# A change to a kernel

A Trainium2 kernel in raw Bass. Each change is traced through the code before it is run; then its result is given, and at the end why.

## The inputs

From the reference program:

~~~python
kernel_name = 'mk_prb_d2_jaxref_r4_50a30c'
~~~

The reference program's inputs, by name, type and shape:

~~~text
L0_attn_x: float32 [1, 4096, 256]
L0_attn_w_qkv: float32 [768, 256]
L0_attn_w_out: float32 [256, 256]
L0_attn_b_out: float32 [256]
L0_attn_proj: float32 [8, 32, 128]
L0_ffn_weight: float32 [256, 256]
L0_ffn_bias: float32 [256]
L1_attn_Wq: float32 [256, 256]
L1_attn_bq: float32 [256]
L1_attn_Wk: float32 [256, 256]
L1_attn_bk: float32 [256]
L1_attn_Wv: float32 [256, 256]
L1_attn_bv: float32 [256]
L1_attn_Wo: float32 [256, 256]
L1_attn_bo: float32 [256]
L1_attn_W1: float32 [256, 1024]
L1_attn_b1: float32 [1024]
L1_attn_W2: float32 [1024, 256]
L1_attn_b2: float32 [256]
L1_attn_g1: float32 [256]
L1_attn_beta1: float32 [256]
L1_attn_g2: float32 [256]
L1_attn_beta2: float32 [256]
L1_ffn_Wfc_s: float32 [256, 1024]
L1_ffn_bfc_s: float32 [1024]
L1_ffn_Wproj_s: float32 [1024, 256]
L1_ffn_bproj_s: float32 [256]
L1_ffn_Wr: float32 [256, 8]
L1_ffn_Wfc: float32 [8, 256, 1024]
L1_ffn_bfc: float32 [8, 1024]
L1_ffn_Wproj: float32 [8, 1024, 256]
L1_ffn_bproj: float32 [8, 256]
~~~

## The kernel

This version passes the check below. Parts that the changes do not touch are left out, as marked.

~~~python
from contextlib import ExitStack
import concourse.bass as bass
from concourse import mybir
f32 = mybir.dt.float32
bf16 = mybir.dt.bfloat16
u32 = mybir.dt.uint32
ALU = mybir.AluOpType
ACT = mybir.ActivationFunctionType
AX = mybir.AxisListType
P = 128
N_TOK = 4096
D = 256
DC = D // P
BLK = 512
NB = N_TOK // BLK
TPB = BLK // P
# ... lines 17 to 22 left out
HG = 4
NG = H1 // HG
# ... lines 25 to 30 left out
HID = 1024
HC = HID // P
NE = 8
NT = N_TOK // P
TOPK = 2
ET = 256
# ... lines 37 to 39 left out
EBUF = 3
def semaphores(nc, ctx, phase, names):
    return {n: ctx.enter_context(nc.semaphore(f"{phase}_{n}")) for n in names.split()}
# ... lines 43 to 52 left out
def wait_alone(eng, sem, value, spare):
    eng.wait_ge(sem, value)
    eng.sem_inc(spare, 1)
# ... lines 56 to 60 left out
BANKS = 4
STEPS_LN, STEPS_FP6 = 2 * TPB, 9
# ... lines 63 to 69 stand in the diff
        S = semaphores(nc, ctx, "f", "x_load x2_load tab_load wq_load pj_load wr_load w_load ident_ok consts pchain zero_ok "
                 "p_fill p_drain x_fill x_drain f_fill f_drain w_fill w_drain b_fill b_drain g_fill g_drain c_fill c_drain "
                 "wd_fill wd_drain chain0 chain1 chain2 chainf chainw rstd0_in rstd0_out rstd1_in rstd1_out rstd2_out pool1 "
                 "xn_ready xd_ready feat xb_ready den_ready xn1_ready z_ready rot_ready hi_ready r1_ready mid_ready lo_ready "
                 "wq_ready turned bias_ok store_t store_p store_v store_r store_x store_z spare")
        ident = sb("ident", [P, P])
        winmask = sb("winmask", [P, P])
        ones32 = sb("ones32", [P, HD0])
        mhalf = sb("mhalf", [P, TPB])
# ... lines 79 to 85 stand in the diff
        wdT = sb("wdT", [P, DC, D])
        wqk = sb("wqk", [P, DC, 2 * D])
# ... lines 88 to 91 left out
        bqk = sb("bqk", [P, 4])
        g1c = sb("g1c", [P, DC])
# ... lines 94 to 105 stand in the diff
        ER = 4
        E = sb("E", [P, ER, BLK])
        R = sb("R", [P, ER, BLK])
        QP = sb("QP", [P, H0, 2, BLK])
# ... lines 110 to 115 left out
        xn1T = sb("xn1T", [P, DC, BLK])
# ... lines 117 to 134 left out
        F = ctx.enter_context(nc.psum_tensor("f_F", [P, 4, BLK], f32))
        W = ctx.enter_context(nc.psum_tensor("f_W", [P, 2, BLK], f32))
        G = ctx.enter_context(nc.psum_tensor("f_G", [P, 2, BLK], f32))
        NP_, NX, NF, NW, NB_, NC = 2 * DC + 2 + DC, DC, 2 * H0, H0 + 6, 2 * DC, 6
        W_ATT, W_OUT = H0, H0 + 4
        GATE_BANK = 2
# ... lines 141 to 148 left out
        def _(sp):
            def rows(t, i):
                return t[bass.ds(i * BLK, BLK), :].rearrange("(t p) c -> p t c", p=P)
            sp.dma_start(X[:], rows(io["x"], 0)).then_inc(S["x_load"], 16)
            sp.dma_start(wqkv[:], io["wqkvT"].rearrange("(c p) n -> p c n", p=P)).then_inc(S["wq_load"], 16)
            sp.dma_start(projp[:], io["proj"].rearrange("(k j) e f -> (j e) k f", k=DC)).then_inc(S["pj_load"], 16)
            sp.dma_start(wraw[:], io["ffn_w"].rearrange("(o p) n -> p o n", p=P)).then_inc(S["wr_load"], 16)
            for dst, src in (
# ... lines 157 to 164 left out
                (g1c[:], io["g1c"]),
                (be1c[:], io["be1c"]),
# ... lines 167 to 174 stand in the diff
                if it == 1:
                    sp.wait_ge(S["zero_ok"], 1)
                    sp.dma_start(scr["xs"].rearrange("(a p) c -> p a c", p=P),
                                 zero[:].unsqueeze(1).to_broadcast([P, SLOTS // P, D])).then_inc(S["store_z"], 16)
                if it == 2:
                    sp.dma_start(tab[:], io["rope"][:, :, 0:BLK]).then_inc(S["tab_load"], 16)
                if b is not None:
                    sp.wait_ge(S["w_drain"], (b + 1) * NW)
                    sp.dma_start(rows(scr["resid"], b), X2[:]).then_inc(S["store_r"], 16)
# ... lines 184 to 189 left out
                if b is not None:
                    sp.wait_ge(S["xn1_ready"], (b + 1) * TPB)
                    sp.dma_start(rows(scr["xn1"], b), XN1[:]).then_inc(S["store_x"], 16)
# ... lines 193 to 195 left out
                if b is not None:
                    sp.wait_ge(S["b_drain"], b * NB_ + DC)
                    sp.dma_start(scr["xn1T"][:, bass.ds(b * BLK, BLK)].rearrange("(c p) n -> p c n", p=P),
                                 xn1T[:]).then_inc(S["store_t"], 16)
# ... lines 200 to 212 left out
        def _(pool):
# ... lines 214 to 274 left out
        def _(act):
            A = nc.scalar
# ... lines 277 to 367 left out
                wait_alone(dve, c.sem, c.base + c.n, S["spare"])
# ... lines 369 to 491 left out
        def _(pe):
# ... lines 493 to 551 left out
            for it in range(ROUNDS):
# ... lines 553 to 622 left out
                if a is not None:
# ... lines 624 to 632 left out
                    for t in range(TPB):
                        for k in range(DC):
                            last = T.matmul(W[:, t // 2, t % 2 * D:(t % 2 + 1) * D], attT[:, k, t * P:(t + 1) * P],
# ... lines 636 to 638 left out
                if it == 0:
                    pe.wait_ge(S["wq_ready"], 1)
                    for k in range(DC):
                        for o in range(DC):
                            last = T.transpose(F[:, k, o * P:(o + 1) * P], wraw[:, o, k * P:(k + 1) * P], ident[:])
# ... lines 644 to 674 left out
def scratch(nc):
    def dram(name, shape, dt=f32):
        return nc.dram_tensor("scr_" + name, shape, dt).ap()
    return {
# ... lines 679 to 681 left out
        "att": dram("att", (NG, P, N_TOK)),
    }
ROUTE_STEPS = (1, 2, 4, 8, 16)
SHIFTS = 2
HALF = 64
LEADING = HALF // HD1
SIDES = HG // 2
CHUNKS = HG * KT
ABANKS = 7
WIDE = 1
# ... lines 692 to 702 stand in the diff
TURN_CHUNK = PERIOD * TURN_PERIOD + HG + 3
RING = 12
# ... lines 705 to 713 left out
    return HALF * side + HD1 * (len(Q_PART) - LEADING)
def side_rows(side):
# ... lines 716 to 722 stand in the diff
        def pb(name, shape, dt=f32):
            return ctx.enter_context(nc.psum_tensor("a_" + name, shape, dt))
# ... lines 725 to 736 stand in the diff
        MX = [sb(f"MX{j}", [P, SIDES, PAIRS]) for j in range(2)]
        neg = sb("neg", [P, HG * TPB])
        negparts = sb("negparts", [P, SIDES, SHIFTS, HS * TPB], bf16)
# ... lines 740 to 743 left out
        row_load = (S["row_load0"], S["row_load1"])
        row_store = (S["row_store0"], S["row_store1"])
        PS = pb("PS", [P, ABANKS, BLK])
        OT = pb("OT", [P, BLK])
        def score_bank(c):
# ... lines 749 to 754 stand in the diff
        homes = [(XR[0][:].rearrange("p t c -> p (t c)"), TPB * D), (XR[1][:].rearrange("p t c -> p (t c)"), TPB * D),
                 (RT[:], SORT_WORDS)]
        ends = [0] * len(homes)
        def part(*shape):
            size = 1
            for d in shape:
                size *= d
            i = 0
            while ends[i] + size > homes[i][1]:
                i += 1
            v = homes[i][0][:, ends[i]:ends[i] + size]
            ends[i] += size
            return v.rearrange("p (a b) -> p a b", b=shape[1]) if len(shape) == 2 else v
# ... lines 768 to 779 left out
        def _(pool):
# ... lines 781 to 786 left out
            def shifts(n):
                G = nc.gpsimd
# ... lines 789 to 794 left out
                sides = neg[:].rearrange("p (s c) -> p s c", s=SIDES)
# ... lines 796 to 798 left out
            identf = pre["ident"]
# ... lines 800 to 802 left out
                                    base=0, pattern=[[-1, P]], channel_multiplier=1).then_inc(S["pchain"], 1)
            pool.wait_ge(S["pchain"], 2)
# ... lines 805 to 817 stand in the diff
                for t in range(TPB):
                    for k in range(TOPK):
                        pool.wait_ge(S["av_done"], (n + 1) * KT + (t * TOPK + k) * 3)
                        nc.gpsimd.indirect_dma_start(
                            out=scr["xs"], out_offset=bass.IndirectOffsetOnAxis(ap=slot[:, k, i * TPB + t:i * TPB + t + 1], axis=0),
# ... lines 823 to 831 left out
        def _(sp):
            sp.sem_inc(S["att_store"], 17)
# ... lines 834 to 846 left out
            def load_v(G, sem):
                w = HG * 2 * HD1
                sp.dma_start(VG[G % 2][:], scr["va"][:, G * w:(G + 1) * w].rearrange(
                    "(k p) c -> p k c", p=P)).then_inc(sem, 16)
            def load_group(G):
                for r in range(len(Q_PART)):
                    early = S["first"] if G == 0 and r < LEADING else load[G % 2]
                    load_q(G, r, 0, early)
                    load_k(G, r, early)
                for b in range(1, NB):
                    for r in range(len(Q_PART)):
                        load_q(G, r, b, load[G % 2])
# ... lines 859 to 864 stand in the diff
                                 negT[side * rows:(side + 1) * rows, :]).then_inc(S["negmax_load"], 16)
            def store_out(n, G, b):
                sp.wait_ge(S["o_copied"], n + 2)
                sp.dma_start(scr["att"][G, :, bass.ds(b * BLK, BLK)], OS[:]).then_inc(S["att_store"], 16)
            def load_rows(i):
# ... lines 870 to 872 left out
                sp.dma_start(XR[j][:], scr["xn1"][i * BLK:(i + 1) * BLK, :].rearrange(
# ... lines 874 to 879 left out
                if 2 <= n - FIRST_ROWS + 1 < NB:
                    load_rows(n - FIRST_ROWS + 1)
# ... lines 882 to 889 stand in the diff
                if G:
# ... lines 891 to 911 left out
            sp.wait_ge(S["att_store"], NG * NB * 16 + 17)
        @block.tensor
        def _(pe):
            T = nc.tensor
# ... lines 916 to 929 left out
            def score(j, b, c, p, bank=score_bank):
                u, h = c // HG, HEAD_ORDER[c // HG % 2][c % HG]
                half, q = side_rows(h // HS), p * HS + h % HS
                return T.matmul(bank(c), KS[j][half, q, u * P:(u + 1) * P],
                                QS[j][half, bass.ds((b * HG + q) * BLK, BLK)], start=p == 0, stop=p == 1)
            def weigh(n, u):
# ... lines 936 to 939 left out
                for i in range(HG):
                    h = HEAD_ORDER[u % 2][i]
                    w = slice(h * 2 * HD1, (h + 1) * 2 * HD1)
                    last = T.matmul(OT[w, :], VG[j][:, u, w], PT[:, (n * CHUNKS + HG * u + i) % RING, :],
                                    start=u == 0, stop=u == KT - 1)
                last.then_inc(S["av_done"], 1)
            def one_block(G, b, next1, next2):
                n, j = G * NB + b, G % 2
                event = first_event(n)
                for k in range(KT // 2):
# ... lines 950 to 954 left out
                    def part(d, p):
                        if d < HG or more:
                            return score(j, b, c + d, p)
                        return score(*next1, d - HG, p)
# ... lines 959 to 999 left out
                    part(5, 1).then_inc(S["qk_done"], 1)
                    if blk:
                        pe.wait_ge(S["mp_free"], freed[1])
                        side_max(1, 0, *blk, y + 2).then_inc(S["mp_full"], 1)
                        freed[1] = event + 6
                    pe.wait_ge(S["mp_free"], freed[3])
# ... lines 1006 to 1009 left out
                    part(7, 1).then_inc(S["qk_done"], 2)
                    if blk:
                        pe.wait_ge(S["exp_done"], at + 4)
                        pe.wait_ge(S["mp_free"], freed[0])
                        side_max(0, 0, *blk, y + 3)
                        side_max(4, 1, *blk, y + 3).then_inc(S["mp_full"], SIDES)
# ... lines 1016 to 1018 left out
            def last_block(G, b):
                n, j = G * NB + b, G % 2
                pe.wait_ge(S["mp_free"], first_event(n))
# ... lines 1022 to 1029 left out
                        score(j, b, c + 1, 1, last_bank).then_inc(S["qk_done"], 2)
                for u in range(KT):
# ... lines 1032 to 1052 stand in the diff
                score(0, 0, c, 1).then_inc(S["qk_done"], 1)
            for G in range(NG):
                j, last = G % 2, G == NG - 1
# ... lines 1056 to 1061 stand in the diff
                    last_block(G, NB - 1)
                else:
                    one_block(G, NB - 1, (1 - j, 0), (1 - j, 1))
        @block.scalar
        def _(act):
# ... lines 1067 to 1078 left out
            def spread(n, k):
                act.wait_ge(S["negmax_turned"], n + 1)
                if n:
                    act.wait_ge(S["negmax_load"], n * 16 * SIDES)
                nc.scalar.copy(negT[:], negT_ps(k)).then_inc(S["negmaxT_copied"], 1)
            def one_block(n, more):
                for c in range(HG, CHUNKS):
                    if more and c == TURN_CHUNK:
                        spread(n + 1, TURN)
                    exp(n, c)
                if more:
                    for c in range(HG):
                        exp(n + 1, c)
# ... lines 1092 to 1098 stand in the diff
                one_block(n, True)
            one_block(NG * NB - 1, False)
        @block.vector
        def _(dve):
            V = nc.vector
            r = Chain(dve, S["rchain"])
            r.step(V.tensor_reduce(g1s[0], LG[:], AX.X, ALU.max))
            V.tensor_tensor(gt[0], LG[:], bcast(g1s[0], NE), ALU.subtract).then_inc(S["gate_in"], 1)
# ... lines 1107 to 1119 left out
            V.tensor_tensor(both, pick[0], pick[1], ALU.add).then_inc(S["both_ok"], 1)
# ... lines 1121 to 1127 left out
            V.tensor_copy(flat(count), PS[:, 1, 0:NT * NE]).then_inc(S["tables_ok"], 1)
            def sorting():
# ... lines 1130 to 1139 left out
                spare = run[1 - len(ROUTE_STEPS) % 2]
# ... lines 1141 to 1153 left out
                end = tiles[1]
# ... lines 1155 to 1180 left out
            def two_maxima(n, e, bank, x):
                dve.wait_ge(S["mp_full"], e)
                V.tensor_reduce(MX[n % 2][:, :, x], PS[:, bank:bank + SIDES, :], AX.X,
                                ALU.max).then_inc(S["mp_free"], SIDES)
            def maximum(n, e, side, bank, x):
                dve.wait_ge(S["mp_full"], e)
                V.reduce_max(MX[n % 2][:, side, x:x + 1], PS[:, bank, :], AX.X).then_inc(S["mp_free"], 1)
            def shifts_first():
                dve.wait_ge(S["mp_free"], SIDES * PAIRS)
# ... lines 1190 to 1194 left out
            def one_block(n, more1, more2):
                e = first_event(n)
                for k in range(KT // 2):
# ... lines 1198 to 1210 left out
                    if 4 * (k + 1) == PAIRS - LEAD and more1:
                        dve.wait_ge(S["mp_free"], e)
# ... lines 1213 to 1222 stand in the diff
                one_block(n, n + 1 < blocks, n + 2 < blocks)
def routed_experts(nc, io, scr, owner, tt, pre):
    with ExitStack() as ctx:
        def sb(name, shape, dt=f32):
            return ctx.enter_context(nc.sbuf_tensor("e_" + name, shape, dt))
        S = semaphores(nc, ctx, "e", "turned rows_ready up_done hid_ready "
                 "down_done y_ready store0 store1 store2 spare")
        load = (pre["load0"], pre["load1"], pre["load2"])
        store = (S["store0"], S["store1"], S["store2"])
        ident = pre["ident"]
        WF, WP, BF, BP, XS = pre["WF"], pre["WP"], pre["BF"], pre["BP"], pre["XS"]
        xT = [sb(f"xT{j}", [P, DC, ET]) for j in range(EBUF)]
        hT = [sb(f"hT{j}", [P, HC, ET]) for j in range(EBUF)]
        Y = [sb(f"Y{j}", [P, ESUB, D]) for j in range(EBUF)]
        UPB = 4
        UP = ctx.enter_context(nc.psum_tensor("e_up", [P, UPB, BLK], f32))
        DN = ctx.enter_context(nc.psum_tensor("e_dn", [P, ESUB, BLK], f32))
        TP = ctx.enter_context(nc.psum_tensor("e_tp", [P, BLK], f32))
# ... lines 1241 to 1245 left out
        def _(pool):
            def tiles_begun(n):
                pool.wait_ge(S["up_done"], n * HC)
# ... lines 1249 to 1252 left out
        def _(sp):
# ... lines 1254 to 1270 left out
        def _(pe):
            T = nc.tensor
            def turn(j, n):
                pe.wait_ge(S["rows_ready"], n + 1)
                for t in range(ESUB):
                    for k in range(DC):
                        last = T.transpose(TP[:, k * ET + t * P:k * ET + (t + 1) * P], XS[j][:, t, k * P:(k + 1) * P], ident[:])
                last.then_inc(S["turned"], 1)
            def up(j, n, m):
                u = n * HC + m
                pe.wait_ge(S["hid_ready"], u + 1)
                for k in range(DC):
                    last = T.matmul(UP[:, m % UPB, 0:ET], WF[j][:, k, m * P:(m + 1) * P], xT[j][:, k, :],
                                    start=k == 0, stop=k == DC - 1)
                last.then_inc(S["up_done"], 1)
            def down(j, n, m):
                pe.wait_ge(S["hid_ready"], n * HC + m + 1 + UPB)
                for t in range(ESUB):
                    if m == 0:
                        pe.wait_ge(S["y_ready"], n * ESUB + 1)
                    last = T.matmul(DN[:, t, 0:D], hT[j][:, m, t * P:(t + 1) * P], WP[j][:, m, :],
# ... lines 1292 to 1317 left out
        def _(act):
            act.sem_inc(S["hid_ready"], UPB)
            with act.Fori(0, ROUNDS) as g:
                for j in range(EBUF):
                    act.wait_ge(load[j], (g + 1) * LOADS * 16)
                    for m in range(HC):
                        act.wait_ge(S["up_done"], (g * EBUF + j) * HC + m + 1)
                        nc.scalar.activation(hT[j][:, m, :], UP[:, m % UPB, 0:ET], ACT.Gelu_apprx_tanh,
                                             bias=BF[j][:, m:m + 1]).then_inc(S["hid_ready"], 1)
        @block.vector
        def _(dve):
            V = nc.vector
            dve.sem_inc(S["rows_ready"], 1)
            def spread(j, n):
                dve.wait_ge(S["turned"], n + 1)
                V.tensor_copy(xT[j][:].rearrange("p c n -> p (c n)"), TP[:]).then_inc(S["rows_ready"], 1)
            def finish(j, n, g):
                for t in range(ESUB):
# ... lines 1336 to 1338 left out
                    V.tensor_tensor(Y[j][:, t, :], DN[:, t, 0:D], BP[j], ALU.add).then_inc(S["y_ready"], 1)
# ... lines 1340 to 1344 left out
            for j in range(EBUF):
                n = (ROUNDS - 1) * EBUF + j
                if j + 1 < EBUF:
                    spread(j + 1, n + 1)
# ... lines 1349 to 1354 left out
TAIL_W = 12
TAIL_BIG = 5
# ... lines 1357 to 1372 stand in the diff
    tt["be2c"] = sb("be2c", [P, DC])
    tt["bob"] = sb("bob", [P, D])
    tt["b2b"] = sb("b2b", [P, D])
    tt["bpb"] = sb("bpb", [P, D])
    tt["attT"] = sb("attT", [P, DC, BLK])
    for name in ("SUM", "DEN"):
        tt[name] = [sb(f"{name}{j}", [P, DC, BLK]) for j in range(2)]
    for name in ("XN1", "RES"):
        tt[name] = [sb(f"{name}{j}", [P, TPB, D]) for j in range(2)]
    tt["xT"] = [sb(f"xT{j}", [P, DC, BLK]) for j in range(2)]
    return tt
# ... lines 1384 to 1394 left out
def tail_rows(eng, scr, tt, i, ready=lambda k: None):
# ... lines 1396 to 1412 left out
def tail(nc, io, scr, slot, share, tt, pre):
    with ExitStack() as ctx:
        def sb(name, shape, dt=f32):
            return ctx.enter_context(nc.sbuf_tensor("u_" + name, shape, dt))
        S = semaphores(nc, ctx, "u", "pchain chain bias_ok a_filled a_drained w_filled w_drained d_filled d_drained "
                 "rstd_in rstd_out z_ready mixed y_load0 y_load1 out_store")
        y_load = (S["y_load0"], S["y_load1"])
        XN1, RES, xT, attT = tt["XN1"], tt["RES"], tt["xT"], tt["attT"]
        up_w, down_w = (tt["wfs"], tt["w1"]), (tt["wps"], tt["w2"])
# ... lines 1422 to 1432 left out
        HR = 4
        hT = sb("hT", [P, HR, BLK])
# ... lines 1435 to 1438 left out
        A = ctx.enter_context(nc.psum_tensor("u_a", [P, BANKS, BLK], f32))
# ... lines 1440 to 1449 stand in the diff
            def put(i):
# ... lines 1451 to 1453 left out
            for i in range(2, NB):
                put(i - 2)
                tail_rows(sp, scr, tt, i)
# ... lines 1457 to 1460 left out
        def _(pool):
            nc.gpsimd.memset(mhalf[:], -0.5).then_inc(S["pchain"], 1)
            pool.wait_ge(S["pchain"], 1)
            for i in range(NB):
                if i >= 2:
                    pool.wait_ge(S["mixed"], (i - 1) * TPB)
                for t in range(TPB):
                    for k in range(TOPK):
                        n = i * TPB + t
                        nc.gpsimd.indirect_dma_start(
                            out=YG[i % 2][:, t, k, :], out_offset=None, in_=scr["ys"],
                            in_offset=bass.IndirectOffsetOnAxis(ap=slot[:, k, n:n + 1], axis=0)).then_inc(y_load[i % 2], 16)
# ... lines 1473 to 1475 left out
        def _(pe):
            T = nc.tensor
# ... lines 1478 to 1480 left out
            def turn(src, k, use):
                room(use)
                for t in range(TPB):
                    last = T.transpose(A[:, use % BANKS, t * P:(t + 1) * P], src[:, t, k * P:(k + 1) * P], ident[:])
                last.then_inc(S["a_filled"], 1)
# ... lines 1486 to 1489 left out
            def project(i):
                pe.wait_ge(tt["att_ready"], (i + 1) * DC)
                for t in range(TPB):
                    if i and t % 2 == 0:
                        pe.wait_ge(S["w_drained"], 2 * (i - 1) + t // 2 + 1)
                    for k in range(DC):
                        last = T.matmul(W[:, t // 2, t % 2 * D:(t % 2 + 1) * D], attT[:, k, t * P:(t + 1) * P],
                                        tt["wo"][:, k, :], start=k == 0, stop=k == DC - 1)
                    if t % 2:
                        last.then_inc(S["w_filled"], 1)
            def up(i, u):
                m, half, use = u % HC, u // HC, use_up(i, u)
# ... lines 1502 to 1504 left out
                if u == HC:
                    pe.wait_ge(S["a_drained"], use_z(i, DC - 1) + 1)
                src = zT if half else xT[i % 2]
                for k in range(DC):
                    last = T.matmul(A[:, use % BANKS, :], up_w[half][:, k, m * P:(m + 1) * P], src[:, k, :],
                                    start=k == 0, stop=k == DC - 1)
                last.then_inc(S["a_filled"], 1)
            def down(i, u):
# ... lines 1513 to 1535 stand in the diff
            def copy_z(i):
                for k in range(DC):
                    use = use_z(i, k)
                    act.wait_ge(S["a_filled"], use + 1)
                    nc.scalar.activation(zT[:, k, :], A[:, use % BANKS, :], ACT.Identity, bias=tt["be2c"][:, k:k + 1],
# ... lines 1541 to 1548 stand in the diff
                    nc.scalar.activation(hT[:, u % HR, :], A[:, use % BANKS, :], ACT.Relu if u >= HC else ACT.Gelu_apprx_tanh,
                                         bias=(tt["b1c"] if u >= HC else tt["bfs"])[:, m:m + 1]).then_inc(S["a_drained"], 1)
        @block.vector
        def _(dve):
# ... lines 1553 to 1555 left out
            def drain(i):
                j = i % 2
                if i >= 2:
                    dve.wait_ge(S["out_store"], (i - 1) * 16)
                for u in range(2):
                    dve.wait_ge(S["d_filled"], 2 * i + u + 1)
                    V.tensor_tensor(OUT[j][:, 2 * u:2 * u + 2, :], pairs(DN[:, u, :]), RES[j][:, 2 * u:2 * u + 2, :],
                                    ALU.add).then_inc(S["d_drained"], 1)
            dve.wait_ge(tt["w_load"], TAIL_W * 16)
            c.step(V.tensor_tensor(bout[:], tt["b2b"][:], tt["bpb"][:], ALU.add))
            for i in range(NB):
                j = i % 2
                dve.wait_ge(*rows_load(tt, i))
                c.step(V.tensor_tensor(XN1[j][:], XN1[j][:], over(tt["bob"], TPB), ALU.add))
                for u in range(2):
# ... lines 1571 to 1577 stand in the diff
                    c.mark(V.bn_stats(st[:, t, :], Y[:, t, :]))
                dve.wait_ge(S["chain"], c.n)
# ... lines 1580 to 1582 left out
                V.tensor_scalar(ve[:], mv[:, :, 1], EPS, None, ALU.add).then_inc(S["rstd_in"], 1)
                dve.wait_ge(S["rstd_out"], i + 1)
# ... lines 1585 to 1590 stand in the diff
                        attended(dve, V, tt, i + 1, k)
                c.step(V.tensor_tensor(RES[j][:], RES[j][:], Y[:], ALU.add))
                c.step(V.tensor_tensor(RES[j][:], RES[j][:], over(bout, TPB), ALU.add))
                dve.wait_ge(y_load[j], (i // 2 + 1) * TPB * TOPK * 16)
                for k in range(TOPK):
                    for t in range(TPB):
                        ins = V.scalar_tensor_tensor(RES[j][:, t, :], YG[j][:, t, k, :], share[:, k, i * TPB + t:i * TPB + t + 1],
                                                     RES[j][:, t, :], ALU.mult, ALU.add)
# ... lines 1599 to 1601 left out
                            ins.then_inc(S["mixed"], 1)
                    if k == 0:
# ... lines 1604 to 1609 stand in the diff
    pre["K"] = ctx.enter_context(nc.sbuf_tensor("p_K", [P, HG, N_TOK], bf16))
    pre["Q"] = ctx.enter_context(nc.sbuf_tensor("p_Q", [P, NB * HG * BLK], bf16))
    k = pre["K"][:].rearrange("p h n -> p (h n)").bitcast(f32)
    q = pre["Q"][:].bitcast(f32)
    ends = [0, 0]
    def part(mem, i, size):
        a = ends[i]
        ends[i] = a + size
        return mem[:, a:a + size]
# ... lines 1619 to 1627 left out
def fetch_expert(sp, io, scr, owner, pre, j, n):
    load = pre[f"load{j}"]
    e = sp.value_load(owner[0:1, bass.ds(n, 1)], min_val=0, max_val=NE - 1)
    one = bass.ds(e, 1)
    sp.dma_start(pre["XS"][j], scr["xs"][bass.ds(n * ET, ET), :].rearrange("(t p) c -> p t c", p=P)).then_inc(load, 16)
    sp.dma_start(pre["WF"][j], io["Wfc"][one, :, :].rearrange("o (c p) n -> p (o c) n", p=P)).then_inc(load, 16)
    sp.dma_start(pre["BF"][j], io["bfc"][:, one, :].rearrange("p o c -> p (o c)")).then_inc(load, 16)
    sp.dma_start(pre["WP"][j], io["Wproj"][one, :, :].rearrange("o (c p) n -> p (o c) n", p=P)).then_inc(load, 16)
    sp.dma_start(pre["BP"][j], io["bproj"][one, :].rearrange("o n -> (o n)").partition_broadcast(P)).then_inc(load, 16)
def program(nc, io):
    scr = scratch(nc)
    with ExitStack() as ctx:
        share = ctx.enter_context(nc.sbuf_tensor("g_share", [P, TOPK, NT], f32))
# ... lines 1641 to 1651 stand in the diff
    import numpy as np
    import concourse.bacc as bacc
# ... lines 1654 to 1656 left out
    io = {name: nc.dram_tensor(name, a.shape, mybir.dt.from_np(a.dtype), kind="ExternalInput").ap()
          for name, a in arrays.items()}
    io["out"] = nc.dram_tensor("out", (N_TOK, D), f32, kind="ExternalOutput").ap()
# ... lines 1660 to 1662 left out
~~~

## The check

Each version is built for the chip and then run in the instruction-level simulator with its race detector on. The run must end, and the outputs must be finite and agree with the reference within bounds. A version can fail by a data race, a semaphore race, a deadlock, NaN or inf, wrong values, a read of memory that it has not written, or a refusal by the build. The simulator fills memory that was never written with NaN and refuses most reads of bytes that still belong to an earlier tile.

## Change 1, to the kernel above

~~~diff
--- before.py
+++ after.py
@@ -63,7 +63,7 @@
 def at_least(eng, sem, value):
     if not isinstance(value, int) or value > 0:
         eng.wait_ge(sem, value)
-def front(nc, io, scr, LG):
+def front(nc, io, scr, LG, early):
     with ExitStack() as ctx:
         def sb(name, shape, dt=f32):
             return ctx.enter_context(nc.sbuf_tensor("f_" + name, shape, dt))
@@ -79,7 +79,8 @@
         eps4 = sb("eps4", [P, TPB])
         minus4 = sb("minus4", [P, TPB])
         tiny = sb("tiny", [P, 1])
-        wqkv = sb("wqkv", [P, DC, 3 * D])
+        wqkv, X, XN, XD = (early[n] for n in ("wqkv", "X", "XN", "XD"))
+        QT1, QT2, xnT = (early[n] for n in ("QT1", "QT2", "xnT"))
         projp = sb("projp", [P, DC, F0])
         wout = sb("wout", [P, DC, D])
         wraw = sb("wraw", [P, DC, D])
@@ -94,12 +95,6 @@
         be1c = sb("be1c", [P, DC])
         tab = sb("tab", [P, 2, BLK])
         zero = sb("zero", [P, D])
-        X = sb("X", [P, TPB, D])
-        XN = sb("XN", [P, TPB, D])
-        XD = sb("XD", [P, TPB, D])
-        QT1 = sb("QT1", [P, TPB * D])
-        QT2 = sb("QT2", [P, TPB * D])
-        xnT = sb("xnT", [P, DC, BLK])
         xdT = sb("xdT", [P, DC, BLK])
         qkT = sb("qkT", [P, 2 * DC, BLK])
         v0 = sb("v0", [P, 2, TPB, D])
@@ -167,8 +162,26 @@
                 (bvb[:], io["bv"].partition_broadcast(P)),
             ):
                 sp.dma_start(dst, src).then_inc(S["w_load"], 16)
+            def shared_rows(i):
+                n = SHARED[i]
+                sp.wait_ge(S["store_t"], 16 * (n + 1))
+                sp.dma_start(early["xT"][i], scr["xn1T"][:, n * BLK:(n + 1) * BLK].rearrange(
+                    "(c p) n -> p c n", p=P)).then_inc(early["load"], 16)
+            def shared_early():
+                sp.wait_ge(S["xd_ready"], NB)
+                sp.wait_ge(S["p_fill"], NB * NP_)
+                sp.dma_start(early["wfs"], io["Wfc_s"].rearrange("(c p) n -> p c n", p=P)).then_inc(early["load"], 16)
+                sp.dma_start(early["wps"], io["Wproj_s"].rearrange("(c p) n -> p c n", p=P)).then_inc(early["load"], 16)
+                sp.dma_start(early["bias"][:], io["bfc_s"]).then_inc(early["load"], 16)
+                shared_rows(0)
+                shared_rows(1)
             for it in range(ROUNDS):
                 p, a, b, d = blocks(it)
+                if it == NB:
+                    shared_early()
+                if it == NB + 1:
+                    sp.wait_ge(S["x_fill"], NB * NX)
+                    shared_rows(2)
                 if p is not None and p + 1 < NB:
                     sp.wait_ge(S["xn_ready"], (p + 1) * TPB)
                     sp.dma_start(X[:], rows(io["x"], p + 1)).then_inc(S["x_load"], 16)
@@ -692,11 +705,17 @@
 SCORE_BANKS = (4, 0, 5, 4, 2, 6, 3, 5)
 LAST_BANKS = (2, 6, 3, 5, 4, 0, 1)
 HEAD_ORDER = ((0, 2, 3, 1), (0, 2, 1, 3))
-HEAD_BANKS = ((0, 1), (2, 3), (4, 5))
-HEAD_TURN, TURN = 6, 6
+HEAD_BANKS = ((0, 1), (2, 3))
+HEAD_TURN, TURN = 0, 6
 PERIOD = len(SCORE_BANKS)
 PAIRS = HG // 2 * TPB * KB
 LEAD = 12
+SHARED = (1, 2, 3)
+SHARED_UP, SHARED_DOWN = (4, 5), 6
+SHR = 4
+SHARED_UNITS = 4 * HC * len(SHARED) + 2
+SHARED_SORT, SHARED_LOAD = 12, 26
+SHARED_TURN = (SHARED_LOAD + PAIRS + 1) // 4
 TURN_PERIOD = 14
 EVENTS = SIDES * PAIRS
 HEAD_EVENTS = SIDES * (PAIRS + LEAD)
@@ -716,7 +735,7 @@
     return slice(HALF * side, HALF * (side + 1))
 def first_event(n):
     return HEAD_EVENTS + n * EVENTS - (SIDES * LEAD if n == NG * NB - 1 else 0)
-def attention(nc, io, scr, LG, share, slot, owner, pre):
+def attention(nc, io, scr, LG, share, slot, owner, pre, early):
     with ExitStack() as ctx:
         def sb(name, shape, dt=f32):
             return ctx.enter_context(nc.sbuf_tensor("a_" + name, shape, dt))
@@ -725,12 +744,12 @@
         S = semaphores(nc, ctx, "a", "first load0 load1 ones_ok ident_ok pchain chain qk_done exp_done av_done o_copied "
                  "mp_full mp_free maxed shift negmax_ready negmax_turned negmaxT_copied negmax_load "
                  "tri_ok tchain both_ok counted rchain num_load gate_in gate_out tables_ok slots_ok owner_ok "
-                 "att_store row_load0 row_load1 row_store0 row_store1 spare")
+                 "sh_up sh_hid sh_down sh_y sh_store att_store row_load0 row_load1 row_store0 row_store1 spare")
         load = (S["load0"], S["load1"])
         LOADS = SIDES * (NB + 1) * len(Q_PART) + 1
         FIRST = SIDES * 2 * LEADING
         HS = HG // SIDES
-        KS = [pre["K"], sb("KS1", [P, HG, N_TOK], bf16)]
+        KS = [pre["K"], early["K"]]
         QS = [pre["Q"], sb("QS1", [P, NB * HG * BLK], bf16)]
         VG = [sb(f"VG{j}", [P, KT, HG * 2 * HD1]) for j in range(2)]
         PT = sb("PT", [P, RING, BLK])
@@ -749,6 +768,13 @@
             return PS[:, SCORE_BANKS[(c - HG) % PERIOD], :]
         def last_bank(c):
             return PS[:, LAST_BANKS[c % ABANKS], :]
+        n = TPB * D
+        scratch1 = QS[1][:].bitcast(f32)
+        hT = scratch1[:, 0:SHR * BLK].rearrange("p (r n) -> p r n", r=SHR)
+        YS = [scratch1[:, SHR * BLK + i * n:SHR * BLK + (i + 1) * n].rearrange("p (t c) -> p t c", t=TPB)
+              for i in range(len(SHARED))]
+        def shared_bank(u):
+            return OT if u else PS[:, SHARED_DOWN, :]
         def negT_ps(k):
             return PS[:, k, :].bitcast(bf16)[0:SHIFTS * HG * TPB, 0:P]
         RT = sb("RT", [P, SORT_WORDS])
@@ -805,13 +831,19 @@
             nc.gpsimd.tensor_copy(identb[:], identf[:]).then_inc(S["ident_ok"], 1)
             pool.wait_ge(S["ident_ok"], 1)
             pool.wait_ge(S["tables_ok"], 1)
-            for j in range(2):
+            def constant_rows(j):
                 for side in range(SIDES):
                     r0 = shift_row(side)
                     nc.gpsimd.memset(KS[j][r0:r0 + WIN, HS:HG, :], 1.0).then_inc(S["ones_ok"], 1)
                     nc.gpsimd.memset(QS[j][r0:r0 + WIN, :].rearrange("r (b h n) -> r b h n", b=NB, h=HG)[:, :, HS:HG, :],
                                      0.0).then_inc(S["ones_ok"], 1)
-            pool.wait_ge(S["ones_ok"], 4 * SIDES)
+            constant_rows(0)
+            for i, n in enumerate(SHARED):
+                pool.wait_ge(S["sh_y"], 2 * (i + 1))
+                nc.gpsimd.dma_start(scr["resid"][n * BLK:(n + 1) * BLK, :].rearrange("(t p) c -> p t c", p=P), YS[i],
+                                    accum_op=ALU.add).then_inc(S["sh_store"], 16)
+            pool.wait_ge(S["sh_store"], 16 * len(SHARED))
+            constant_rows(1)
             def scatter(i, n):
                 j = i % 2
                 pool.wait_ge(row_load[j], (i // 2 + 1) * 16)
@@ -859,6 +891,8 @@
                 load_v(G, load[G % 2])
             def store_negmax(n, j, b):
                 sp.wait_ge(S["negmaxT_copied"], n + 1)
+                if j:
+                    sp.wait_ge(S["ones_ok"], 4 * SIDES)
                 for side in range(SIDES):
                     rows = SHIFTS * HS * TPB
                     sp.dma_start(QS[j][shift_row(side):shift_row(side) + SHIFTS, bass.ds((b * HG + HS) * BLK, HS * BLK)],
@@ -882,8 +916,9 @@
             sp.dma_start(flat(idxkey), io["idxkey"].partition_broadcast(P)).then_inc(S["num_load"], 16)
             sp.dma_start(flat(num), io["tilenum"].partition_broadcast(P)).then_inc(S["num_load"], 16)
             load_group(0)
-            sp.wait_ge(S["ones_ok"], 4 * SIDES)
+            sp.wait_ge(S["ones_ok"], 2 * SIDES)
             store_negmax(0, 0, 0)
+            sp.wait_ge(S["sh_store"], 16 * len(SHARED))
             load_group(1)
             for G in range(NG):
                 n = G * NB
@@ -1032,21 +1067,58 @@
                     two(HG * (u + 1))
                     two(HG * (u + 1) + 2)
                     weigh(n, u)
+            def shared_up(g, k):
+                m, i = g % HC, g // HC
+                if k == 0 and g >= len(SHARED_UP):
+                    pe.wait_ge(S["sh_hid"], g - 1)
+                last = T.matmul(PS[:, SHARED_UP[g % 2], :], early["wfs"][:, k, m * P:(m + 1) * P], early["xT"][i][:, k, :],
+                                start=k == 0, stop=k == DC - 1)
+                if k == DC - 1:
+                    last.then_inc(S["sh_up"], 1)
+            def shared_down(g, u):
+                m, i = g % HC, g // HC
+                if u == 0:
+                    pe.wait_ge(S["sh_hid"], g + 1)
+                if m == 0 and i:
+                    pe.wait_ge(S["sh_y"], 2 * i - 1 + u)
+                for t in (2 * u, 2 * u + 1):
+                    last = T.matmul(shared_bank(u)[:, t % 2 * D:(t % 2 + 1) * D], hT[:, g % SHR, t * P:(t + 1) * P],
+                                    early["wps"][:, m, :], start=m == 0 and t % 2 == 0, stop=m == HC - 1 and t % 2 == 1)
+                if u:
+                    last.then_inc(S["sh_down"], 1)
+            def shared(units):
+                for q in units:
+                    g, piece_of = (0, q) if q < 2 else ((q + 2) // 4, (q + 2) % 4)
+                    if piece_of >= 2:
+                        shared_down(g - 1, piece_of - 2)
+                    elif g < HC * len(SHARED):
+                        shared_up(g, piece_of)
+            pe.wait_ge(early["load"], 16 * (3 + len(SHARED)))
+            shared(range(SHARED_SORT))
             pe.wait_ge(S["tri_ok"], 2)
             pe.wait_ge(S["both_ok"], 1)
             T.matmul(PS[:, 0, 0:NT * NE], tri, flat(both), start=True, stop=True).then_inc(S["counted"], 1)
             T.matmul(PS[:, 1, 0:NT * NE], ones, flat(both), start=True, stop=True).then_inc(S["counted"], 1)
+            shared(range(SHARED_SORT, SHARED_LOAD))
             pe.wait_ge(S["first"], FIRST * 16)
             pe.wait_ge(S["tables_ok"], 1)
             for x in range(PAIRS):
                 head_pair(x, SIDES * x, 0, 0, x)
+                shared((SHARED_LOAD + x,))
             pe.wait_ge(S["ident_ok"], 1)
+            pe.wait_ge(S["mp_free"], SIDES * PAIRS)
             negmax_transpose(HEAD_TURN, 0)
-            pe.wait_ge(S["ones_ok"], 4 * SIDES)
+            pe.wait_ge(S["ones_ok"], 2 * SIDES)
             pe.wait_ge(load[0], (LOADS - FIRST) * 16)
             for x in range(LEAD):
+                if x == 0:
+                    pe.wait_ge(S["negmaxT_copied"], 1)
                 head_pair(PAIRS + x, SIDES * (PAIRS + x), 0, 1, x)
+                q = SHARED_LOAD + PAIRS + x
+                shared(range(q, SHARED_UNITS) if x == LEAD - 1 else (q,))
             pe.wait_ge(S["mp_free"], HEAD_EVENTS)
+            pe.wait_ge(S["sh_hid"], HC * len(SHARED))
+            pe.wait_ge(S["sh_y"], 2 * len(SHARED))
             pe.wait_ge(S["negmax_load"], 16 * SIDES)
             for c in range(HG):
                 score(0, 0, c, 0)
@@ -1056,6 +1128,7 @@
                 for b in range(NB - 2):
                     one_block(G, b, (j, b + 1), (j, b + 2))
                 if not last:
+                    pe.wait_ge(S["ones_ok"], 4 * SIDES)
                     pe.wait_ge(load[1 - j], (LOADS * ((G + 1) // 2 + 1) - (0 if G % 2 == 0 else FIRST)) * 16)
                 one_block(G, NB - 2, (j, NB - 1), None if last else (1 - j, 0))
                 if last:
@@ -1092,7 +1165,28 @@
                 act.wait_ge(S["av_done"], (n + 2) * KT)
                 act.wait_ge(S["att_store"], n * 16 + 1 + 16)
                 nc.scalar.copy(OS[:], OT[:]).then_inc(S["o_copied"], 1)
-            spread(0, HEAD_TURN)
+            def shared_hidden(g):
+                m = g % HC
+                if g >= SHR:
+                    act.wait_ge(S["sh_down"], g - SHR + 1)
+                act.wait_ge(S["sh_up"], g + 1)
+                nc.scalar.activation(hT[:, g % SHR, :], PS[:, SHARED_UP[g % 2], :], ACT.Gelu_apprx_tanh,
+                                     bias=early["bias"][:, m:m + 1]).then_inc(S["sh_hid"], 1)
+            def shared_sums(i):
+                act.wait_ge(S["sh_down"], HC * (i + 1))
+                for u in range(2):
+                    nc.scalar.copy(YS[i][:, 2 * u:2 * u + 2, :].rearrange("p t c -> p (t c)"),
+                                   shared_bank(u)[:, 0:2 * D]).then_inc(S["sh_y"], 1)
+            act.wait_ge(early["load"], 16 * (3 + len(SHARED)))
+            for g in range(HC * len(SHARED)):
+                if g == SHARED_TURN:
+                    spread(0, HEAD_TURN)
+                shared_hidden(g)
+                if g and g % HC == 0:
+                    shared_sums(g // HC - 1)
+            if SHARED_TURN >= HC * len(SHARED):
+                spread(0, HEAD_TURN)
+            shared_sums(len(SHARED) - 1)
             for c in range(HG):
                 exp(0, c)
             for n in range(NG * NB - 1):
@@ -1213,10 +1307,10 @@
                         V.tensor_reduce(neg[:], MX[(n + 1) % 2][:].rearrange("p s (c k) -> p (s c) k", k=KB), AX.X, ALU.max,
                                         negate=True).then_inc(S["maxed"], 1)
             for x in range(PAIRS):
-                two_maxima(0, SIDES * (x + 1), HEAD_BANKS[x % 3][0], x)
+                two_maxima(0, SIDES * (x + 1), HEAD_BANKS[x % len(HEAD_BANKS)][0], x)
             shifts_first()
             for x in range(LEAD):
-                two_maxima(1, SIDES * (PAIRS + x + 1), HEAD_BANKS[(PAIRS + x) % 3][0], x)
+                two_maxima(1, SIDES * (PAIRS + x + 1), HEAD_BANKS[(PAIRS + x) % len(HEAD_BANKS)][0], x)
             blocks = NG * NB
             sort = sorting()
             for n in range(blocks):
@@ -1357,16 +1451,14 @@
 TAIL_ROWS = EBUF + 3 * TAIL_BIG + 1
 UPS = 2 * HC
 TURN_Z = 6
-TAIL_USES = UPS + DC
-def tail_tiles(nc, ctx):
+NEXT_UP = HC + 3
+def tail_tiles(nc, ctx, early):
     def sb(name, shape, dt=f32):
         return ctx.enter_context(nc.sbuf_tensor("t_" + name, shape, dt))
     tt = semaphores(nc, ctx, "t", "w_load early0 early1 load0 load1 att_ready att_chain")
     tt["wo"] = sb("wo", [P, DC, D])
-    tt["w1"] = sb("w1", [P, DC, HID])
-    tt["w2"] = sb("w2", [P, HC, D])
-    tt["wfs"] = sb("wfs", [P, DC, HID])
-    tt["wps"] = sb("wps", [P, HC, D])
+    for name, mem, c in zip(("w1", "w2", "wfs", "wps"), early["tail"], (DC, HC, DC, HC)):
+        tt[name] = mem.rearrange("p (c n) -> p c n", c=c)
     tt["b1c"] = sb("b1c", [P, HC])
     tt["bfs"] = sb("bfs", [P, HC])
     tt["g2c"] = sb("g2c", [P, DC])
@@ -1440,10 +1532,16 @@
         W = ctx.enter_context(nc.psum_tensor("u_w", [P, 2, BLK], f32))
         DN = ctx.enter_context(nc.psum_tensor("u_d", [P, 2, BLK], f32))
         pairs = lambda bank: bank.rearrange("p (t n) -> p t n", t=2)
+        def first_up(i):
+            return HC if i in SHARED else 0
+        def turn_at(i):
+            return HC if i in SHARED else TURN_Z
+        def uses_to(i):
+            return sum(UPS - first_up(n) + DC for n in range(i))
         def use_up(i, u):
-            return i * TAIL_USES + u + (DC if u >= TURN_Z else 0)
+            return uses_to(i) + u - first_up(i) + (DC if u >= turn_at(i) else 0)
         def use_z(i, k):
-            return i * TAIL_USES + TURN_Z + k
+            return uses_to(i) + turn_at(i) - first_up(i) + k
         block = ctx.enter_context(nc.Block())
         @block.sync
         def _(sp):
@@ -1513,23 +1611,27 @@
                 m, half = u % HC, u // HC
                 pe.wait_ge(S["a_drained"], use_up(i, u) + 1)
                 for t in range(TPB):
-                    if u == 0 and i and t % 2 == 0:
+                    if u == first_up(i) and i and t % 2 == 0:
                         pe.wait_ge(S["d_drained"], 2 * (i - 1) + t // 2 + 1)
                     last = T.matmul(DN[:, t // 2, t % 2 * D:(t % 2 + 1) * D], hT[:, u % HR, t * P:(t + 1) * P],
-                                    down_w[half][:, m, :], start=u == 0 and t % 2 == 0, stop=u == UPS - 1 and t % 2 == 1)
+                                    down_w[half][:, m, :], start=u == first_up(i) and t % 2 == 0,
+                                    stop=u == UPS - 1 and t % 2 == 1)
                     if u == UPS - 1 and t % 2:
                         last.then_inc(S["d_filled"], 1)
             pe.wait_ge(tt["w_load"], TAIL_W * 16)
             for i in range(NB):
-                project(i)
-                for u in range(UPS):
-                    if u == TURN_Z:
+                if i not in SHARED:
+                    project(i)
+                for u in range(first_up(i), UPS):
+                    if u == turn_at(i):
                         turn_z(i)
                     up(i, u)
-                    if u:
+                    if u > first_up(i):
                         down(i, u - 1)
                     elif i:
                         down(i - 1, UPS - 1)
+                    if u == NEXT_UP and i + 1 in SHARED:
+                        project(i + 1)
             down(NB - 1, UPS - 1)
         @block.scalar
         def _(act):
@@ -1541,8 +1643,8 @@
                                          scale=tt["g2c"][:, k:k + 1]).then_inc(S["a_drained"], 1)
             act.wait_ge(tt["w_load"], TAIL_W * 16)
             for i in range(NB):
-                for u in range(UPS):
-                    if u == TURN_Z:
+                for u in range(first_up(i), UPS):
+                    if u == turn_at(i):
                         copy_z(i)
                     m, use = u % HC, use_up(i, u)
                     act.wait_ge(S["a_filled"], use + 1)
@@ -1571,7 +1673,7 @@
                     dve.wait_ge(S["w_filled"], 2 * i + u + 1)
                     V.tensor_tensor(Y[:, 2 * u:2 * u + 2, :], pairs(W[:, u, :]), XN1[j][:, 2 * u:2 * u + 2, :],
                                     ALU.add).then_inc(S["w_drained"], 1)
-                if i:
+                if i and i not in SHARED:
                     drain(i - 1)
                 dve.wait_ge(S["w_drained"], 2 * (i + 1))
                 for t in range(TPB):
@@ -1585,6 +1687,8 @@
                 for t in range(TPB):
                     V.tensor_scalar(Z[:, t, :], Y[:, t, :], mv[:, t, 0:1], rstd[:, t:t + 1],
                                     ALU.subtract, ALU.mult).then_inc(S["z_ready"], 1)
+                if i in SHARED:
+                    drain(i - 1)
                 if i + 1 < NB:
                     dve.wait_ge(*rows_load(tt, i + 1))
                     for k in range(DC):
@@ -1604,6 +1708,29 @@
                         dve.wait_ge(S["chain"], c.n)
                 dve.wait_ge(S["mixed"], (i + 1) * TPB)
             drain(NB - 1)
+def early_memory(nc, ctx):
+    early = semaphores(nc, ctx, "h", "load")
+    early["K"] = ctx.enter_context(nc.sbuf_tensor("h_K", [P, HG, N_TOK], bf16))
+    early["bias"] = ctx.enter_context(nc.sbuf_tensor("h_bias", [P, HC], f32))
+    k = early["K"][:].rearrange("p h n -> p (h n)").bitcast(f32)
+    end = [0]
+    def part(size):
+        a = end[0]
+        end[0] = a + size
+        return k[:, a:a + size]
+    n = TPB * D
+    early["QT1"], early["QT2"], x, xn, xnT = (part(n) for _ in range(5))
+    w = part(DC * 3 * D)
+    xd = part(n)
+    early["X"], early["XN"], early["XD"] = (v.rearrange("p (t c) -> p t c", t=TPB) for v in (x, xn, xd))
+    early["xnT"] = xnT.rearrange("p (c n) -> p c n", c=DC)
+    early["wqkv"] = w.rearrange("p (c n) -> p c n", c=DC)
+    early["wfs"] = k[:, 0:2 * n].rearrange("p (c n) -> p c n", c=DC)
+    early["wps"] = k[:, 2 * n:4 * n].rearrange("p (c n) -> p c n", c=HC)
+    early["xT"] = [v.rearrange("p (c n) -> p c n", c=DC) for v in (xnT, w[:, 0:n], xd)]
+    n = DC * HID
+    early["tail"] = [k[:, i * n:(i + 1) * n] for i in range(4)]
+    return early
 def first_experts(nc, ctx):
     pre = semaphores(nc, ctx, "p", "load0 load1 load2")
     pre["ident"] = ctx.enter_context(nc.sbuf_tensor("p_ident", [P, P], f32))
@@ -1641,11 +1768,12 @@
         slot = ctx.enter_context(nc.sbuf_tensor("g_slot", [P, TOPK, NT], u32))
         owner = ctx.enter_context(nc.sbuf_tensor("g_owner", [P, NTILE], u32))
         LG = ctx.enter_context(nc.sbuf_tensor("g_logits", [P, NT, NE], f32))
-        front(nc, io, scr, LG)
+        early = early_memory(nc, ctx)
+        front(nc, io, scr, LG, early)
         pre = first_experts(nc, ctx)
-        attention(nc, io, scr, LG, share, slot, owner, pre)
+        attention(nc, io, scr, LG, share, slot, owner, pre, early)
         with ExitStack() as late:
-            tt = tail_tiles(nc, late)
+            tt = tail_tiles(nc, late, early)
             routed_experts(nc, io, scr, owner, tt, pre)
             tail(nc, io, scr, slot, share, tt, pre)
 def kernel(**inputs):
~~~

### Trace

1. The diff, hunk by hunk.
   - `front` takes `early`. `wqkv`, `X`, `XN`, `XD`, `QT1`, `QT2` and `xnT` become views of `h_K`.
   - SP in front gains `shared_early` and `shared_rows`, which load the shared expert's weights and three xn1T blocks. They count on `early["load"]`.
   - `HEAD_BANKS` drops to two pairs and `HEAD_TURN` becomes 0. `SHARED_*` constants are added.
   - In attention, `KS[1]` becomes `h_K`; `hT` and `YS` lie in `QS1`; five `sh_*` semaphores are added.
   - Pool splits `constant_rows` and adds three accumulating DMAs to `resid`. SP gets `ones_ok` and `sh_store` waits.
   - PE gains shared units in PSUM banks 4, 5, 6 and OT. ACT gains `shared_hidden` and `shared_sums`.
   - The tail puts four weights in `h_K`, shortens blocks 1 to 3, and moves `project` and `drain`.

2. Space. `h_K` is 4*4096*2 = 32768 B. Front loses 1536*4 + 6*4096 = 30720 B and gains 32768 + 32, a growth of 2080 B. Attention trades KS1 for `h_K` and adds 32 B. The tail trades four 8192 B tiles for it. Front's total cannot be formed from the printed lines.

3. Layout of `h_K` in f32 words: QT1 0-1024, QT2 to 2048, X to 3072, XN to 4096, xnT to 5120, wqkv to 6656, XD to 7680, inside 8192. `wfs` covers QT1 and QT2; `wps` covers X and XN; `xT` covers xnT, the first 1024 words of wqkv, and XD. The tail slices end at exactly 8192.

4. Could these loads hit live front data? SP waits `xd_ready >= NB` and `p_fill >= NB * NP_`, then for XD also `x_fill >= NB * NX`. The projections that read xnT and wqkv are counted by `p_fill`. The engine lines that read QT1, QT2, X and XN are left out, so their last reads cannot be confirmed. `shared_rows` waits for `store_t` 32, 48 and 64. The xn1T source is a single buffer, and those stores lie rounds back. `early["load"]` is waited only at its total, 16*6 = 96, by PE and ACT, so no partial count is trusted.

5. Shared units. q = 0,1 give up(0); q = 2,3 up(1); q = 4,5 down(0); a middle one, q = 89, gives g = 22, piece 3, so down(21,1). q = 94,95 are skipped because g = 24, and q = 97 is down(23,1). `SHARED_UNITS` = 98 matches.
   - Up g waits `sh_hid >= g - 1`, so bank 4 or 5 has been read.
   - hT slot g%4 is rewritten after `sh_down >= g - 3`.
   - Down with m = 0 and i = 1 waits `sh_y` 1, then 2, one per bank.

6. Accumulation in bank 6 and OT: `start=m == 0 and t % 2 == 0`. The Trainium skill's PSUM page says the first matmul clears the whole bank's bits, so the odd t at m = 0 overwrites its clear columns and later m add. The groups use disjoint columns, and no second start falls inside a group.

7. Head turn. With KB = 8 (its line is left out, but 4096/512 fits), PAIRS = 64 and `SHARED_TURN` = 91//4 = 22. ACT runs hidden 0 to 21 before `spread(0, HEAD_TURN)`. PE issues units 0 to 89 before the turn; down(21) needs `sh_hid` 22, which is met. PE waits `mp_free >= 128` before writing bank 0 and `negmaxT_copied` 1 before head pair 64 writes it. The DVE index is now modulo two. `head_pair` itself is left out.

8. Could Pool deadlock? It waits `sh_y` 2, 4 and 6 before `constant_rows(1)`. `sh_y` 6 needs `shared_sums(2)`, which follows `spread(0)`, which needs `negmax_turned` and thus the first shifts. If Pool made those after this point, a cycle would close. DVE has its own `shifts_first`, whose body is left out, as is Pool's loop over `shifts`. The name points to DVE making the first ones. The printed lines neither prove a cycle nor exclude one.

9. Reuse of `h_K` and `QS1`. Pool's `constant_rows(1)` and SP's `load_group(1)` both follow `sh_store` 48. That rests on `sh_y` 6, then `sh_down` 24, hence on the last PE reads of wfs, wps, xT and hT. `ones_ok` gains four per call: waits on 4 serve j = 0, and waits on 8 precede group 1's scores and `store_negmax` with j = 1. Words 2048 to 5120 of 8192 hold YS.

10. The accumulating DMA is issued from GpSimd, which the Trainium skill's DMA page requires. Its three destinations are different rows, each named once. Front's writes of `resid` lie before the block boundary, and tail reads come after attention, whose Pool waits `sh_store` 48.

11. After the head, PE waits `mp_free` HEAD_EVENTS, `sh_hid` 24 and `sh_y` 6 before scores and weigh touch banks 4, 5, 6 and OT. This closes the bank conflict with ACT.

12. Tail numbering. A full block has 18 uses, a shared one 10. Block 1 starts at 18: z uses 18 and 19, up(8) use 20, up(15) use 27. Block 2 starts at 28. PE and ACT both turn z at u = 8. The hT slots run on from 15%4 = 3 to 8%4 = 0.

13. Tail order. PE in block 0 at u = 11 runs project(1), after turn_z(0) at u = 6. Does DVE overwrite Z too soon now that `drain` comes later? It waits `w_filled` from project(1), which PE completes after turn_z(0). For block 2, project(2) follows turn_z(1) at u = 8. Then turn_z(1), up(1,8), down(0,15) lets `drain(0)` run, and the next attended block follows it. Rows 2 need put(0), which that drain feeds; no cycle forms. Block 4 projects at its start, and `drain(3)` precedes its z.

14. Arithmetic. YS holds the shared expert without its output bias. The tail still adds `bpb` through `bout` once and runs only the second half for blocks 1 to 3. The sums agree with the full computation up to rounding.

15. Weighing. Every traced count closes. The riskiest new access is the overlay of group 1's K and Q buffers, closed by `sp.wait_ge(S["sh_store"], 16 * len(SHARED))` and Pool's equal wait. What remains open is Pool's place in the first shifts and front's hidden readers of the overlaid tiles; a hang would be the first failure if one exists. The forecast is a pass with moderate confidence.

Verdict before the run: it passes the check (chance of passing: 66 in 100).

### Result

The version deadlocked.

~~~text
DeadlockException: Deadlock detected!
simulate(): machine quiescent with 26 timeline(s) still parked — deadlock:
  core 0 I-31379: parked on SemWait { wait: SyncWait { sync_type: semaphore, id: 171, ant_name: Some("a_qk_done"), wait_mode: sem_ge_imm, wait_value: Some(1), wait_reg: None }, receive_overhead_ns: 8 }
  core 0 I-44048: parked on SemWait { wait: SyncWait { sync_type: semaphore, id: 175, ant_name: Some("a_mp_full"), wait_mode: sem_ge_imm, wait_value: Some(152), wait_reg: None }, receive_overhead_ns: 11 }
  core 0 I-4748: parked on SemWait { wait: SyncWait { sync_type: semaphore, id: 177, ant_name: Some("a_maxed"), wait_mode: sem_ge_imm, wait_value: Some(1), wait_reg: None }, receive_overhead_ns: 35 }
[cut]
~~~

## Trying a fix

The printed part of the message, which is cut, shows ACT parked on `a_qk_done` 1, at `exp(0, 0)`, so its 24 `shared_hidden` calls are over. `a_mp_full` 152 is DVE's wait for the last head pair, SIDES * (64 + 12), which also gives PAIRS = 64; the `a_maxed` 1 waiter is likely Pool's later `shifts`. PE stopped before that pair. In the LEAD loop q = 26 + 64 + x, so x = 8 already gives 98, past the last unit, 97. For q = 98 and 99 nothing is issued. At x = 10, q = 100 gives g = 25, piece 2, hence `shared_down(24, 0)`. It waits `sh_hid` 25, but only 24 increments exist. The added `else (q,)` is unbounded. A repair can cap single units at `SHARED_UNITS`. The PAIRS loop ends at q = 89 and needs none.

~~~diff
--- before.py
+++ after.py
@@ -1116,5 +1116,5 @@
                 head_pair(PAIRS + x, SIDES * (PAIRS + x), 0, 1, x)
                 q = SHARED_LOAD + PAIRS + x
-                shared(range(q, SHARED_UNITS) if x == LEAD - 1 else (q,))
+                shared(range(q, SHARED_UNITS if x == LEAD - 1 else min(q + 1, SHARED_UNITS)))
             pe.wait_ge(S["mp_free"], HEAD_EVENTS)
             pe.wait_ge(S["sh_hid"], HC * len(SHARED))
~~~

Units 90 to 97 are still issued once each at x = 0 to 7; from x = 8 the range is empty, so PE reaches head pair 75 and `mp_full` 152. All 24 hidden and down counts stay closed, and no space or semaphore total changes. The risk lies in code the hang hid: the overlaid group 1 buffers and the renumbered tail. Their printed counts close, but left-out lines keep this short of certain. Chance of passing: 77 in 100.

The patched version failed with a data race.

~~~text
RaceCondition: Serialization hazard (Pool instruction with Q7 core 0 writing SBUF partitions 32-47 then Pool instruction with Q7 core 2 writing SBUF partitions 32-47): the earlier instruction is Pool instruction #170 and engine Pool is only synchronized with Pool instructions through #165 when the current instruction issues; two Q7 cores both reading, or both writing, the same 16 SBUF partitions at the same time can corrupt data and hang the Pool engine (seen on trn2 hardware). Make the Pool engine wait for the earlier instruction's completion before it issues the current one.
Earlier instruction:
I-4744 :  PL Memset out=[dt.bfloat16@a_QS1_set+525312:[[16384, 32], [2048, 8], [1, 1024]]] mode=Const constant=0  update:S[a_ones_ok]++1
Current instruction:
[cut]
~~~

### A second try, on top of the first

The first fault is gone: Pool now gets past its `a_maxed` wait, and a second fault that the hang hid shows. I-4744 is the Q memset of `constant_rows(1)`: offset 525312 = 32 * 16384 + 1024, so it starts at partition 32, where core 0 writes 32-47. The current instruction is cut; core 2 writing 32-47 means that its operand starts at partition 0, likely one of `shifts`. The change dropped Pool's `pool.wait_ge(S["ones_ok"], 4 * SIDES)` after the second set of memsets. Nothing printed makes Pool wait for instruction #170; the completions known to it end at #165. A repair can supply a wait on 2 * SIDES * (j + 1) increments, 4 then 8. Inside `constant_rows` it covers both calls; the first has the same slip, and increments 5 to 8 then follow the counted four.

~~~diff
--- before.py
+++ after.py
@@ -838,4 +838,5 @@
                     nc.gpsimd.memset(QS[j][r0:r0 + WIN, :].rearrange("r (b h n) -> r b h n", b=NB, h=HG)[:, :, HS:HG, :],
                                      0.0).then_inc(S["ones_ok"], 1)
+                pool.wait_ge(S["ones_ok"], 2 * SIDES * (j + 1))
             constant_rows(0)
             for i, n in enumerate(SHARED):
~~~

Each call adds 2 * SIDES = 4 increments, so the waits for 4 and 8 are met by Pool's own earlier memsets and cannot close a cycle. Later Pool instructions, whatever partition they start on, issue only after every constant row has landed. PE's and SP's waits for 4 and 8 stay right. The remaining risk is code that the run had not reached: groups 1 onward in the shared buffer, and the renumbered tail. Chance of passing: 79 in 100.

The patched version passed the check.

The run confirms both repairs together: the head finishes and the Pool race is gone, though the patched version was not run on a chip. Both faults are cured, with the overlap kept. "the first has the same slip" goes too far: the message names only a memset of `constant_rows(1)`, so the wait for 4 is not proven necessary. `shared` still has no bound of its own at `if piece_of >= 2:`. The readings of `shifts` were guesses at left-out lines.

## Why change 1 failed

A wait can end only if its count is ever produced, so filler units must stop at `SHARED_UNITS`. Before the change no filler stood in the head loops. A chip would hang too: the Trainium skill's hang page lists unsatisfiable semaphore waits as a cause.

The second rule is that program order on Pool does not order its Q7 cores. They are counted from the start partition of the operand, so two Pool instructions with different starts can put two cores on the same 16 partitions, a hazard that is real on trn2. The earlier instruction's completion has to be waited for. Before the change, Pool's wait for 4 * SIDES `ones_ok` increments stood after both sets of memsets and gave that order. The change kept waits for this count on PE and SP, but those hold back PE and SP, not Pool's next instruction. The wait for 8 after `constant_rows(1)` restores it.

The trace in hindsight. Step 5 is true for the units that it evaluates, but it is incomplete. It said "`SHARED_UNITS` = 98 matches" and stopped at q = 97, without checking whether a caller passes a larger q. Step 7 had PAIRS = 64 and units up to 89 before the turn, but no step ran the LEAD loop to its last trips.

Step 11 treated PE's waits after the head as reached, and step 15's "Every traced count closes" was false. Step 8's open question about Pool and the first shifts was not the cause: the patched version keeps that order and ends.

Step 9 listed the `ones_ok` waits without noting that Pool's own had gone. Step 1 reported the split of `constant_rows` and did not name the dropped wait either. The missing wait was the second fault, which the hang hid.

To carry over. When a list of work units is spread over loops as filler, evaluate the unit index at every call site's last trip, including the trip before the special-cased last one. Compare it with the unit count, and check that no call passes an index past the end, or that every branch of the dispatcher which such an index can reach ignores it. When a block of instructions is split or moved, check also that the wait which followed it still stands on the same engine, or that another wait gives the order that it gave.
